# A change to a kernel

A Trainium2 kernel in raw Bass. Each change is traced through the code before it is run; then its result is given, and at the end why.

## The inputs

From the reference program:

~~~python
kernel_name = 'mk_gnn_ffn_d2_gnn_r32_2df3e9'
~~~

The reference program's inputs, by name, type and shape:

~~~text
x: float32 [3125, 256]
src: int32 [53125]
dst: int32 [53125]
edge_weight1: float32 [53125, 1]
L0_gnn_Wq: float32 [256, 256]
L0_gnn_Wk: float32 [256, 256]
L0_gnn_Wv: float32 [256, 256]
L0_gnn_Wp: float32 [256, 256]
L0_gnn_bp: float32 [256]
L0_gnn_ln1_g: float32 [256]
L0_gnn_ln1_b: float32 [256]
L0_gnn_ln2_g: float32 [256]
L0_gnn_ln2_b: float32 [256]
L0_gnn_W1: float32 [256, 1024]
L0_gnn_b1: float32 [1024]
L0_gnn_W2: float32 [1024, 256]
L0_gnn_b2: float32 [256]
L0_ffn_router_w: float32 [8, 256]
L0_ffn_w1: float32 [8, 256, 256]
L0_ffn_b1: float32 [8, 256]
L0_ffn_w2: float32 [8, 256, 256]
L0_ffn_b2: float32 [8, 256]
L1_gnn_W0: float32 [256, 256]
L1_gnn_b0: float32 [256]
L1_gnn_g0: float32 [256]
L1_gnn_beta0: float32 [256]
L1_gnn_W1: float32 [256, 256]
L1_gnn_b1: float32 [256]
L1_gnn_g1: float32 [256]
L1_gnn_beta1: float32 [256]
L1_ffn_Wr: float32 [256, 8]
L1_ffn_br: float32 [8]
L1_ffn_ln_g: float32 [8, 256]
L1_ffn_ln_b: float32 [8, 256]
L1_ffn_W1: float32 [8, 256, 1024]
L1_ffn_b1: float32 [8, 1024]
L1_ffn_W2: float32 [8, 1024, 256]
L1_ffn_b2: float32 [8, 256]
~~~

## The kernel

This version passes the check below. Parts that the changes do not touch are left out, as marked.

~~~python
import math
import numpy as np
import concourse.bass as bass
from concourse import mybir
from contextlib import ExitStack
F32 = mybir.dt.float32
I32 = mybir.dt.int32
ALU = mybir.AluOpType
ACT = mybir.ActivationFunctionType
AX = mybir.AxisListType
ALL_MAX = bass.bass_isa.ReduceOp.max
P = 128
N = 3125
D = 256
KD = D // P
# ... lines 16 to 25 left out
BT = 256
# ... lines 27 to 31 left out
VW = D + HEADS
# ... lines 33 to 75 left out
class Chain:
    def __init__(self, eng, sem):
        self.eng, self.sem, self.n = eng, sem, 0
    def __call__(self, ins):
        ins.then_inc(self.sem, 1)
        self.n += 1
        self.eng.wait_ge(self.sem, self.n)
def over_tiles(eng, step, count=NT):
    step(0, 0, 0, True, False)
    step(1, 1, 0, True, False)
    with eng.Fori(1, (count - 1) // 2) as i:
        step(2 * i, 0, i, False, False)
        step(2 * i + 1, 1, i, False, False)
    step(count - 1, 0, (count - 1) // 2, False, True)
# ... lines 90 to 109 left out
def wait_if(eng, sem, value):
    if not isinstance(value, int) or value > 0:
        eng.wait_ge(sem, value)
# ... lines 113 to 129 left out
def at(i, n=1):
    return bass.ds(i, n)
# ... lines 132 to 167 left out
        def sb(name, shape, dt=F32):
            return s.enter_context(nc.sbuf_tensor(name, shape, dt))
        def sem(name):
            return s.enter_context(nc.semaphore(name))
# ... lines 172 to 295 left out
def qkv(k):
# ... lines 297 to 299 left out
    with ExitStack() as s:
        def sb(name, shape, dt=F32):
            return s.enter_context(nc.sbuf_tensor(name, shape, dt))
        def sem(name):
            return s.enter_context(nc.semaphore(name))
        w = sb("qkv_w", [P, KD, 3 * D])
        hs = [sb(f"h_row{b}", [P, D]) for b in range(2)]
        hT = [sb(f"hT{b}", [P, KD, P]) for b in range(2)]
# ... lines 308 to 312 left out
        pT = [s.enter_context(nc.psum_tensor(f"p_hT{b}", [P, KD, P], F32)) for b in range(2)]
# ... lines 314 to 386 left out
        def _(act):
            act.activation(bound[:, 0:1], k["EPSC"][:], ACT.Sqrt)
            def copy_turned(n, b):
                act.wait_ge(turned, n + 1)
                wait_if(act, mm_done, n - 1)
                act.copy(hT[b][:], pT[b][:]).then_inc(hT_ready, 1)
# ... lines 393 to 405 left out
        def _(pe):
            def turn(n, b):
                pe.wait_ge(h_ready, n + 1)
                wait_if(pe, hT_ready, n - 1)
                for c in range(KD):
                    mm = pe.transpose(pT[b][:, c, :], hs[b][:, c * P:(c + 1) * P], ident)
                mm.then_inc(turned, 1)
            def step(n, b, i, first, last):
# ... lines 414 to 419 left out
                for out, lo, hi in ((pQ[b], 0, D), (pKV[b], D, 3 * D)):
                    for c in range(KD):
                        mm = pe.matmul(out[:, 0:hi - lo], hT[b][:, c, :], w[:, c, lo:hi], start=(c == 0),
                                       stop=(c == KD - 1))
# ... lines 424 to 427 left out
def sort_by_source(k):
# ... lines 429 to 431 left out
    with ExitStack() as s:
        def sb(name, shape, dt=F32):
            return s.enter_context(nc.sbuf_tensor(name, shape, dt))
        def sem(name):
            return s.enter_context(nc.semaphore(name))
# ... lines 437 to 454 left out
        for name in ("slots_in", "slots_out"):
            slots = a[name].rearrange("(p r) d -> p r d", p=P)
            count = slots.shape[1]
            fills += [slots[:, lo:min(lo + NT + 1, count), :] for lo in range(0, count, NT + 1)]
# ... lines 459 to 474 left out
        def _(dve):
# ... lines 476 to 502 left out
            for w in range(NT):
                ins = dve.scalar_tensor_tensor(out=cum[:, w, :], in0=cum[:, w, :], scalar=adj[:, w:w + 1],
                                               in1=oh[:, w, :], op0=ALU.add, op1=ALU.mult)
            link(ins)
# ... lines 507 to 534 left out
def attention_edges(k):
# ... lines 536 to 539 left out
    with ExitStack() as s:
        def sb(name, shape, dt=F32):
            return s.enter_context(nc.sbuf_tensor(name, shape, dt))
        def sem(name):
            return s.enter_context(nc.semaphore(name))
# ... lines 545 to 555 left out
        pT = [s.enter_context(nc.psum_tensor(f"p_turned{q}", [P, 4, P], F32)) for q in range(2)]
        pA = [s.enter_context(nc.psum_tensor(f"p_sums{b}", [P, 4 * P], F32)) for b in range(2)]
        kv_in = [k[f"kv_in{r}"] for r in range(RING)]
        idx_ready, bias_ready, tally = sem("idx_ready"), sem("bias_ready"), sem("tally")
# ... lines 560 to 574 left out
        def _(pool):
            def step(b, s, i, first):
# ... lines 577 to 581 left out
                pool.sem_inc(tally, 1)
                pool.tensor_copy(idx[p][:], k["SRC"][:, at(t, GT)]).then_inc(idx_ready, 1)
                pool.wait_ge(idx_ready, b + 1)
                for q in range(2):
                    r, u = 2 * s + q, 2 * b + q
                    wait_if(pool, wv_ready, u + 1 - RING)
                    pool.sem_inc(tally, 1)
# ... lines 589 to 593 left out
        def _(dve):
# ... lines 595 to 641 left out
            dve.sem_inc(acc_done, 2)
# ... lines 643 to 654 left out
        def _(act):
            def onehots(u, r, q):
                act.wait_ge(off_ready, u + 1)
                wait_if(act, oh_ready, u - 1)
                for j in range(2):
                    ins = act.activation(dist[q][:, j, :], iota, ACT.Square, bias=off[q][:, j:j + 1])
                ins.then_inc(dist_ready, 1)
                act.wait_ge(dist_ready, u + 1)
                wait_if(act, sums_ready, u - 3)
                act.activation(oh[r][:], dist[q][:], ACT.Relu, bias=C[:, C_ONES:C_ONES + 1],
                               scale=-1.0).then_inc(oh_ready, 1)
            def copy_turned(u, q):
                act.wait_ge(turned, u + 1)
                wait_if(act, q_ready, u - 1)
                act.copy(oht[q][:], pT[q][:, 0:2, :]).then_inc(oht_ready, 1)
            def step(b, s, i, first):
                p = s % 2
                for q in range(2):
# ... lines 673 to 676 left out
                    for j in range(2):
                        ins = act.activation(wv[q][:, j, D:VW], score[q][:, j, :], ACT.Exp,
                                             bias=bias[p][:, 2 * q + j:2 * q + j + 1])
                    ins.then_inc(exp_ready, 1)
# ... lines 681 to 690 left out
        def _(pe):
            def turn(u, r, q):
                pe.wait_ge(oh_ready, u + 1)
                wait_if(pe, oht_ready, u - 1)
                for j in range(2):
                    mm = pe.transpose(pT[q][:, j, :], oh[r][:, j, :], ident)
                mm.then_inc(turned, 1)
            def spread_q(u, q, w):
                pe.wait_ge(oht_ready, u + 1)
                wait_if(pe, score_ready, u - 1)
                for j in range(2):
                    mm = pe.matmul(pQ[q][:, j, 0:VW], oht[q][:, j, :], QX[:, at(w), :].squeeze(1), start=True,
# ... lines 703 to 731 left out
def attention_max(k):
# ... lines 733 to 735 left out
    with ExitStack() as s:
        def sb(name, shape, dt=F32):
            return s.enter_context(nc.sbuf_tensor("amax_" + name, shape, dt))
        def sem(name):
            return s.enter_context(nc.semaphore("amax_" + name))
# ... lines 741 to 745 left out
        pT = s.enter_context(nc.psum_tensor("amax_p_turned", [P, 4 * P], F32))
        pQ = s.enter_context(nc.psum_tensor("amax_p_q", [P, 4 * P], F32))
        pC = [s.enter_context(nc.psum_tensor(f"amax_p_cand{b}", [P, 4, P], F32)) for b in range(2)]
        idx_ready, tally, kv_in = sem("idx_ready"), sem("tally"), k["amax_kv_in"]
# ... lines 750 to 760 left out
        def _(pool):
            def tile(v, g, j):
                t, = table_values(nc, mybir.EngineType.Pool, k["GROUPS"], 2 * g, [ET])
                pool.wait_ge(tile_done, v + 1)
                pool.sem_inc(tally, 1)
                pool.tensor_copy(idx[:], k["SRC"][:, at(t + j)]).then_inc(idx_ready, 1)
                pool.wait_ge(idx_ready, v + 1)
                pool.sem_inc(tally, 1)
# ... lines 769 to 772 left out
        def _(dve):
            STEPS = 8
            def tile(v, g, j):
                def then(ins, n):
                    ins.then_inc(step, 1)
# ... lines 778 to 781 left out
                dve.sem_inc(oh_ready, 1)
                then(dve.tensor_scalar(pen[:], oh[:], -1.0, FAR, ALU.add, ALU.mult), 2)
                dve.wait_ge(turned, v + 1)
                dve.tensor_copy(oht[:], pT[:, 0:P]).then_inc(oht_ready, 1)
# ... lines 786 to 799 left out
                dve.sem_inc(tile_done, 1)
            dve.sem_inc(tile_done, 1)
            dve.memset(most[:], -FAR).then_inc(step, 1)
            dve.wait_ge(step, 1)
            dve.sem_inc(step, -1)
# ... lines 805 to 807 left out
        def _(pe):
            def tile(v, g, j):
                w, = table_values(nc, mybir.EngineType.PE, k["GROUPS"], 2 * g + 1, [NT])
                pe.wait_ge(oh_ready, v + 1)
                pe.transpose(pT[:, 0:P], oh[:], ident).then_inc(turned, 1)
                pe.wait_ge(oht_ready, v + 1)
                pe.matmul(pQ[:, 0:D], oht[:], QX[:, at(w), 0:D].squeeze(1), start=True, stop=True).then_inc(q_ready, 1)
# ... lines 815 to 819 left out
def attention_out(k):
    nc, a, C, X, ACC, R, ST = k["nc"], k["a"], k["C"], k["X"], k["ACC"], k["R"], k["ST"]
    ident = C[:, C_IDENT:C_IDENT + P]
    with ExitStack() as s:
        def sb(name, shape, dt=F32):
            return s.enter_context(nc.sbuf_tensor(name, shape, dt))
        def sem(name):
            return s.enter_context(nc.semaphore(name))
        w, bp = sb("proj_w", [P, KD, D]), sb("proj_b", [P, D])
        rec = sb("inv_weights", [P, NT + 1, HEADS])
        o = [sb(f"attn_rows{b}", [P, D]) for b in range(2)]
        oT = [sb(f"attn_turned{b}", [P, KD, P]) for b in range(2)]
        part = [sb(f"proj_part{b}", [P, D]) for b in range(2)]
        pT = [s.enter_context(nc.psum_tensor(f"p_attn_turned{b}", [P, 4, P], F32)) for b in range(2)]
# ... lines 834 to 838 left out
        block = s.enter_context(nc.Block())
        @block.gpsimd
        def _(pool):
            records(pool)
        @block.sync
        def _(sp):
            sp.dma_start(w[:], a["w_p"]).then_inc(w_in, 16)
            sp.dma_start(bp[:], a["rows0"][:, 0, :]).then_inc(w_in, 16)
        @block.vector
        def _(dve):
            link = Chain(dve, step_done)
            link(dve.tensor_scalar(rec[:], ACC[:, :, D:VW], 1e-37, None, ALU.max))
            link(dve.reciprocal(rec[:], rec[:]))
            def divide(n, b):
                wait_if(dve, turned, n - 1)
                dve.tensor_tensor(o[b][:].unsqueeze(1).rearrange("p o (h c) -> p o h c", c=HD),
                                  ACC[:, at(n), 0:D].rearrange("p o (h c) -> p o h c", c=HD),
                                  rec[:, at(n), :].unsqueeze(3).to_broadcast([P, 1, HEADS, HD]),
                                  ALU.mult).then_inc(o_ready, 1)
            def step(n, b, i, first, last):
                if not last:
                    divide(n + 2, b)
                dve.wait_ge(mm_done, n + 1)
                dve.scalar_tensor_tensor(out=part[b][:].unsqueeze(1), in0=X[:, at(n), :], scalar=column(k["RSTD"], n),
                                         in1=pO[b][:, 0:D].unsqueeze(1), op0=ALU.mult,
                                         op1=ALU.add).then_inc(part_ready, 1)
                dve.wait_ge(part_ready, n + 1)
                dve.scalar_tensor_tensor(out=R[:, at(n), :], in0=part[b][:].unsqueeze(1), scalar=column(k["NMR"], n),
                                         in1=bp[:].unsqueeze(1), op0=ALU.add, op1=ALU.add).then_inc(r_ready, 1)
                dve.wait_ge(r_ready, n + 1)
                dve.bn_stats(ST[:, at(n), :], R[:, at(n), :])
            divide(0, 0)
            divide(1, 1)
            dve.wait_ge(w_in, 32)
            over_tiles(dve, step)
        @block.scalar
        def _(act):
            def step(n, b, i, first, last):
                act.wait_ge(turned, n + 1)
                wait_if(act, mm_done, n - 1)
                act.copy(oT[b][:], pT[b][:, 0:KD, :]).then_inc(oT_ready, 1)
            over_tiles(act, step)
        @block.tensor
        def _(pe):
            def turn(n, b):
                pe.wait_ge(o_ready, n + 1)
                wait_if(pe, oT_ready, n - 1)
                for c in range(KD):
                    mm = pe.transpose(pT[b][:, c, :], o[b][:, c * P:(c + 1) * P], ident)
                mm.then_inc(turned, 1)
            def step(n, b, i, first, last):
                if not last:
                    turn(n + 1, 1 - b)
                pe.wait_ge(oT_ready, n + 1)
                wait_if(pe, part_ready, n - 1)
                for c in range(KD):
                    mm = pe.matmul(pO[b][:, 0:D], oT[b][:, c, :], w[:, c, :], start=(c == 0), stop=(c == KD - 1))
                mm.then_inc(mm_done, 1)
            turn(0, 0)
            pe.wait_ge(w_in, 32)
            over_tiles(pe, step)
def mlp_blocks(k, name, hidden, experts, affine):
    nc, a, C, R, ST = k["nc"], k["a"], k["C"], k["R"], k["ST"]
    ident = C[:, C_IDENT:C_IDENT + P]
    HC, BR = hidden // P, BT // P
    W1, W2 = 0, KD * hidden
    B1 = W2 + HC * D
    G, B, B2 = B1 + HC, B1 + HC + KD, B1 + HC + 2 * KD
    SIZE = B2 + D
    NPK = 2 if experts else 1
    NH = 3
    BLOCKS = -(-NT // BR)
    with ExitStack() as s:
        def sb(what, shape, dt=F32):
            return s.enter_context(nc.sbuf_tensor(name + what, shape, dt))
        def sem(what):
            return s.enter_context(nc.semaphore(name + what))
        pack = k["PACK"] if experts else [sb("_weights", [P, SIZE])]
        rows = [sb(f"_rows{b}", [P, BR, D]) for b in range(2)]
        tT = [sb(f"_turned{b}", [P, KD, BT]) for b in range(2)]
# ... lines 919 to 925 stand in the diff
              for b in range(2)]
        pack_in = k["PACK_IN"] if experts else [sem("_pack_in")]
        rows_in = [sem(f"_rows_in{b}") for b in range(2)]
# ... lines 929 to 935 stand in the diff
        records = part and store_records(k, s, part)
        block = s.enter_context(nc.Block())
        slots_in = a["slots_in"].rearrange("(j r p) d -> j p r d", p=P, r=BR)
        slots_out = a["slots_out"].rearrange("(j r p) d -> j p r d", p=P, r=BR)
        def over_blocks(eng, step):
            if experts:
                n = eng.value_load(k["EPAIRS"][0:1, 0:1], min_val=2, max_val=NBLK // 2)
                over_odd(eng, n, step)
                return n
            over_tiles(eng, step, BLOCKS)
        @block.sync
        def _(sp):
            if not experts:
                sp.dma_start(gb[:], a["rows0"][:, 1:3, :]).then_inc(gb_in, 16)
                sp.dma_start(pack[0][:], a["ffn"][0]).then_inc(pack_in[0], 16)
                return
            def load_rows(j, b, used):
                wait_if(sp, turned, used)
# ... lines 954 to 964 stand in the diff
                sp.dma_start(slots_out[at(j)].squeeze(0), y[b][:]).then_inc(y_out[b], 16)
            def step(j, b, i, first, last):
# ... lines 967 to 983 stand in the diff
            @block.gpsimd
            def _(pool):
                records(pool)
        @block.vector
        def _(dve):
            def prepare(j, b):
                if not experts:
                    wait_if(dve, fin, j - 1)
                    for r in range(BR):
                        ins = normalise(dve, k, rows[b][:, r, :].unsqueeze(1), R[:, at(BR * j + r), :], BR * j + r)
                    ins.then_inc(norm, 1)
                    dve.wait_ge(norm, j + 1)
                    wide = [P, BR, D]
                    dve.tensor_tensor(rows[b][:], rows[b][:], gb[:, 0, :].unsqueeze(1).to_broadcast(wide),
                                      ALU.mult).then_inc(scaled, 1)
                    dve.wait_ge(scaled, j + 1)
                    dve.tensor_tensor(rows[b][:], rows[b][:], gb[:, 1, :].unsqueeze(1).to_broadcast(wide),
                                      ALU.add).then_inc(rows_ready, 1)
            def copy_turned(j, b):
# ... lines 1003 to 1012 stand in the diff
            def step(j, b, i, first, last):
                if not last:
                    prepare(j + 1, 1 - b)
# ... lines 1016 to 1024 stand in the diff
                    ins.then_inc(y_ready, 1)
                else:
                    for r in range(BR):
                        ins = dve.tensor_tensor(y[b][:, r, :], pY[b][r][:, 0:D], rows[b][:, r, :], ALU.add)
                    ins.then_inc(y_ready, 1)
                    dve.wait_ge(y_ready, j + 1)
                    dve.tensor_tensor(R[:, at(BR * j, BR), :], y[b][:], bias2.unsqueeze(1).to_broadcast([P, BR, D]),
                                      ALU.add).then_inc(fin, 1)
                    dve.wait_ge(fin, j + 1)
                    for r in range(BR):
                        dve.bn_stats(ST[:, at(BR * j + r), :], R[:, at(BR * j + r), :])
            half = [0]
            if not experts:
                dve.wait_ge(gb_in, 16)
            prepare(0, 0)
            copy_turned(0, 0)
            if not experts:
                dve.wait_ge(pack_in[0], 16)
            over_blocks(dve, step)
        @block.scalar
        def _(act):
            def step(j, b, i, first, last):
                if not first:
                    act.wait_ge(y_done, j - 1)
                for h in range(HC):
                    c = h % NH
                    act.wait_ge(hidden_done, HC * j + h + 1)
                    act.activation(hid[b][:, h, :], pH[c][:, 0:BT], ACT.Gelu,
                                   bias=pack[b % NPK][:, B1 + h:B1 + h + 1]).then_inc(gelu_done, 1)
            act.activation(y[0][:, 0, 0:1], k["EPSC"][:], ACT.Gelu)
            over_blocks(act, step)
        @block.tensor
        def _(pe):
            def turn(j, b):
                if experts:
                    pe.wait_ge(rows_in[b], 16 * (half[0] + 1))
                else:
                    pe.wait_ge(rows_ready, j + 1)
                wait_if(pe, tT_ready, j)
                for r in range(BR):
                    for c in range(KD):
                        mm = pe.transpose(pT[:, c, r * P:(r + 1) * P], rows[b][:, r, c * P:(c + 1) * P], ident)
                mm.then_inc(turned, 1)
            def step(j, b, i, first, last):
                w = pack[b % NPK]
                if experts:
                    pe.wait_ge(pack_in[b], 16 * (i + 1))
                pe.wait_ge(tT_ready, j + 1)
                for h in range(HC):
                    c = h % NH
                    wait_if(pe, gelu_done, HC * j + h + 1 - (NH if h >= NH else 0) - (0 if h >= NH else h + 1))
                    for d in range(KD):
                        lo = W1 + d * hidden + h * P
                        mm = pe.matmul(pH[c][:, 0:BT], w[:, lo:lo + P], tT[b][:, d, :], start=(d == 0),
                                       stop=(d == KD - 1))
                    mm.then_inc(hidden_done, 1)
                if not last:
                    half[0] = i + b
                    turn(j + 1, 1 - b)
                wait_if(pe, y_ready, j - 1)
                for h in range(HC):
                    pe.wait_ge(gelu_done, HC * j + h + 1)
                    for r in range(BR):
                        mm = pe.matmul(pY[b][r][:, 0:D], hid[b][:, h, r * P:(r + 1) * P],
                                       w[:, W2 + h * D:W2 + (h + 1) * D], start=(h == 0), stop=(h == HC - 1))
                mm.then_inc(y_done, 1)
            half = [0]
            turn(0, 0)
            if not experts:
                pe.wait_ge(pack_in[0], 16)
            over_blocks(pe, step)
def ffn(k):
    nc, a, X, R, ST = k["nc"], k["a"], k["X"], k["R"], k["ST"]
    finish_ln(k, "1")
    mlp_blocks(k, "ffn", FFN, False, False)
    finish_ln(k, "2")
    with ExitStack() as s:
        gb = s.enter_context(nc.sbuf_tensor("ln2_rows", [P, 2, D], F32))
        gb_in, normed = s.enter_context(nc.semaphore("ln2_rows_in")), s.enter_context(nc.semaphore("normed"))
        step_done, x_ready = s.enter_context(nc.semaphore("ffn_step")), s.enter_context(nc.semaphore("ffn_x_ready"))
# ... lines 1105 to 1113 left out
        def _(act):
            for c, part in chunks_:
                for n in range(part.start, part.stop):
                    ins = act.activation(R[:, n, :], R[:, n, :], ACT.Identity, bias=k["NMR"][:, n:n + 1],
                                         scale=k["RSTD"][:, n:n + 1])
                ins.then_inc(normed, 1)
# ... lines 1120 to 1138 left out
def moe_route(k, layer):
# ... lines 1140 to 1143 left out
    with ExitStack() as s:
        def sb(name, shape, dt=F32):
            return s.enter_context(nc.sbuf_tensor(tag + name, shape, dt))
        def sem(name):
            return s.enter_context(nc.semaphore(tag + name))
        router, rbias = sb("w", [P, KD, NEXP]), sb("b", [P, NT * NEXP])
        tok = [sb(f"tok{b}", [P, D]) for b in range(2)]
        tT = [sb(f"tok_turned{b}", [P, KD, P]) for b in range(2)]
        lg, prob, cand, hit1, hit2 = (sb(n, byexp) for n in ("logits", "prob", "cand", "hit1", "hit2"))
        top = sb("top", [P, NT])
        m1, m2, rank, wsum = (sb(n, [P, NT]) for n in ("first", "second", "rank", "wsum"))
# ... lines 1155 to 1159 left out
        pT = [s.enter_context(nc.psum_tensor(f"{tag}p_turned{b}", [P, 4, P], F32)) for b in range(2)]
# ... lines 1161 to 1163 left out
        w_in, tok_ready, turned, tT_ready = sem("w_in"), sem("tok_ready"), sem("turned"), sem("tt_ready")
# ... lines 1165 to 1257 left out
        def _(act):
            def step(n, b, i, first, last):
                act.wait_ge(turned, n + 1)
                wait_if(act, mm_done, n - 1)
                act.copy(tT[b][:], pT[b][:, 0:KD, :]).then_inc(tT_ready, 1)
# ... lines 1263 to 1266 left out
        def _(pe):
            def turn(n, b):
                pe.wait_ge(tok_ready, n + 1)
                wait_if(pe, tT_ready, n - 1)
                for c in range(KD):
                    mm = pe.transpose(pT[b][:, c, :], tok[b][:, c * P:(c + 1) * P], ident)
                mm.then_inc(turned, 1)
            def step(n, b, i, first, last):
                if not last:
                    turn(n + 1, 1 - b)
                pe.wait_ge(tT_ready, n + 1)
                wait_if(pe, lg_ready, n - 1)
                for c in range(KD):
                    mm = pe.matmul(pL[b][:, 0:NEXP], tT[b][:, c, :], router[:, c, :], start=(c == 0),
                                   stop=(c == KD - 1))
# ... lines 1282 to 1304 left out
def moe_scatter(k, layer):
# ... lines 1306 to 1308 left out
    with ExitStack() as s:
        def sem(name):
            return s.enter_context(nc.semaphore(tag + name))
        rows = [s.enter_context(nc.sbuf_tensor(f"{tag}rows{b}", [P, D], F32)) for b in range(2)]
        idx = [s.enter_context(nc.sbuf_tensor(f"{tag}idx{b}", [P, TOPK], I32)) for b in range(2)]
        rows_ready, idx_ready, tally = sem("rows_ready"), sem("idx_ready"), sem("tally")
# ... lines 1315 to 1317 left out
        def _(sp):
            for b in range(2):
                e, = table_values(nc, mybir.EngineType.SP, k["BLOCKEXP"], b, [NEXP - 1])
                sp.dma_start(k["PACK"][b][:], a[f"experts{layer}"][at(e)].squeeze(0)).then_inc(k["PACK_IN"][b], 16)
# ... lines 1322 to 1330 left out
        def _(pool):
            def step(n, b, i, first, last):
# ... lines 1333 to 1335 left out
                pool.sem_inc(tally, 1)
                pool.tensor_copy(idx[b][:].unsqueeze(1), k["SLOT"][:, at(n), :]).then_inc(idx_ready, 1)
                pool.wait_ge(idx_ready, n + 1)
                pool.sem_inc(tally, 1)
# ... lines 1340 to 1345 left out
def moe_combine(k, layer):
    nc, a, X, ST = k["nc"], k["a"], k["X"], k["ST"]
    tag = f"combine{layer}_"
    with ExitStack() as s:
        def sem(name):
            return s.enter_context(nc.semaphore(tag + name))
# ... lines 1352 to 1355 left out
        idx_ready, tally, r_ready = sem("idx_ready"), sem("tally"), sem("r_ready")
# ... lines 1357 to 1360 left out
        def _(pool):
            def step(n, b, i, first, last):
                wait_if(pool, second_done, n - 3)
                pool.sem_inc(tally, 1)
                pool.tensor_copy(idx[b][:].unsqueeze(1), k["CSLOT"][:, at(n), :]).then_inc(idx_ready, 1)
                pool.wait_ge(idx_ready, n + 1)
                pool.sem_inc(tally, 1)
# ... lines 1368 to 1373 left out
        def _(dve):
            def step(n, b, i, first, last):
                dve.wait_ge(y_in[b], 32 * (i + 1))
                w = [k["W12"][:, at(n), j] for j in range(TOPK)]
                dve.scalar_tensor_tensor(out=sums[b][:, 0, :], in0=y[b][:, 0, :], scalar=w[0],
                                         in1=X[:, at(n), :].squeeze(1), op0=ALU.mult, op1=ALU.add).then_inc(first_done, 1)
# ... lines 1380 to 1409 left out
def moe(k, layer):
    nc = k["nc"]
    with ExitStack() as s:
# ... lines 1413 to 1419 left out
        size = k["a"][f"experts{layer}"].shape[2]
        k["PACK"] = [s.enter_context(nc.sbuf_tensor(f"pack{layer}_{b}", [P, size], F32)) for b in range(2)]
        k["PACK_IN"] = [s.enter_context(nc.semaphore(f"pack_in{layer}_{b}")) for b in range(2)]
        moe_scatter(k, layer)
        mlp_blocks(k, f"experts{layer}", (D, FFN)[layer], True, layer == 1)
# ... lines 1425 to 1429 left out
def store_records(k, stack, part):
    nc, first = k["nc"], sum(RBATCH[:part])
# ... lines 1432 to 1435 left out
    copied, tally = stack.enter_context(nc.semaphore(tag + "copied")), stack.enter_context(nc.semaphore(tag + "tally"))
    def program(pool):
        def step(j, b, i, fresh, last):
            lo = RB * first + RB * j
            if not fresh:
                pool.wait_ge(stored[b], 16 * RB * i)
                pool.sem_inc(tally, 1)
# ... lines 1443 to 1445 left out
            pool.sem_inc(tally, 1)
# ... lines 1447 to 1477 left out
def gnn_edges(k, layer):
    nc, a, C, AGG = k["nc"], k["a"], k["C"], k["AGG"]
    iota = C[:, C_IOTA:C_IOTA + P]
    HALF = STURN // 2
# ... lines 1482 to 1484 left out
    with ExitStack() as s:
        def sb(name, shape, dt=F32):
            return s.enter_context(nc.sbuf_tensor(tag + name, shape, dt))
        def sem(name):
            return s.enter_context(nc.semaphore(tag + name))
# ... lines 1490 to 1494 left out
        idx_ready, tally = sem("idx_ready"), sem("tally")
        rows_in = [k[f"agg{layer}_rows_in{r}"] for r in range(HALF)]
# ... lines 1497 to 1505 left out
        def _(pool):
            def step(i, first):
                for h in range(2):
                    if not first:
                        pool.wait_ge(mm_done, STURN * i - STURN + HALF * h + HALF)
                        pool.sem_inc(tally, 1)
                    pool.tensor_copy(idx[h][:], recs[:, at(STURN * i + HALF * h, HALF), 0]).then_inc(idx_ready, 1)
                    pool.wait_ge(idx_ready, 2 * i + h + 1)
                    pool.sem_inc(tally, 1)
                    for j in range(HALF):
                        r = HALF * h + j
                        pool.indirect_dma_start(rows[r][:, 0:D], None, a[f"xg{layer}"], bass.IndirectOffsetOnAxis(
                            ap=idx[h][:, j:j + 1], axis=0)).then_inc(rows_in[r // 2], 16)
            over_turns(pool, step)
        @block.vector
        def _(dve):
# ... lines 1522 to 1541 left out
            dve.sem_inc(acc_done, 2)
            if layer == 0:
                for r in range(STURN):
                    ins = dve.memset(rows[r][:, D:D + 1], 1.0)
                ins.then_inc(ones_ready, 1)
# ... lines 1547 to 1554 left out
        def _(pe):
            def step(i, first):
                for r in range(STURN):
                    if r % 2 == 0:
                        pe.wait_ge(rows_in[r // 2], 32 * i + 32)
# ... lines 1560 to 1566 left out
def gnn_nodes(k, layer):
# ... lines 1568 to 1570 left out
    with ExitStack() as outer:
        brows = outer.enter_context(nc.sbuf_tensor(tag + "brows", [P, 3, D], F32))
        with ExitStack() as s:
            def sb(name, shape, dt=F32):
                return s.enter_context(nc.sbuf_tensor(tag + name, shape, dt))
            def sem(name):
                return s.enter_context(nc.semaphore(tag + name))
            w, rec = sb("w", [P, KD, D]), sb("inv_degree", [P, NT + 1])
            z = [sb(f"z{b}", [P, D]) for b in range(2)]
            zT = [sb(f"z_turned{b}", [P, KD, P]) for b in range(2)]
            pT = [s.enter_context(nc.psum_tensor(f"{tag}p_turned{b}", [P, 4, P], F32)) for b in range(2)]
# ... lines 1582 to 1611 left out
            def _(act):
                def step(n, b, i, first, last):
                    act.wait_ge(turned, n + 1)
                    wait_if(act, mm_done, n - 1)
                    act.copy(zT[b][:], pT[b][:, 0:KD, :]).then_inc(zT_ready, 1)
                over_tiles(act, step)
            @block.tensor
            def _(pe):
                def turn(n, b):
                    pe.wait_ge(z_ready, n + 1)
                    wait_if(pe, zT_ready, n - 1)
                    for c in range(KD):
                        mm = pe.transpose(pT[b][:, c, :], z[b][:, c * P:(c + 1) * P], ident)
                    mm.then_inc(turned, 1)
                def step(n, b, i, first, last):
# ... lines 1627 to 1630 left out
                    for c in range(KD):
                        mm = pe.matmul(pO[b][:, 0:D], zT[b][:, c, :], w[:, c, :], start=(c == 0), stop=(c == KD - 1))
# ... lines 1633 to 1637 left out
        with ExitStack() as s:
            def sem(name):
                return s.enter_context(nc.semaphore(tag + name))
# ... lines 1641 to 1662 left out
            def _(act):
                def normed_chunk(part):
                    for n in range(part.start, part.stop):
                        ins = act.activation(R[:, n, :], R[:, n, :], ACT.Identity, bias=k["NMR"][:, n:n + 1],
                                             scale=k["RSTD"][:, n:n + 1])
                    ins.then_inc(normed, 1)
# ... lines 1669 to 1791 left out
~~~

## The check

Each version is built for the chip and then run in the instruction-level simulator with its race detector on. The run must end, and the outputs must be finite and agree with the reference within bounds. A version can fail by a data race, a semaphore race, a deadlock, NaN or inf, wrong values, a read of memory that it has not written, or a refusal by the build. The simulator fills memory that was never written with NaN and refuses most reads of bytes that still belong to an earlier tile.

## Change 1, to the kernel above

~~~diff
--- before.py
+++ after.py
@@ -919,7 +919,7 @@
         hid = [sb(f"_hidden{b}", [P, HC, BT]) for b in range(2)]
         y = [sb(f"_y{b}", [P, BR, D]) for b in range(2)]
         gb = None if experts else sb("_affine_rows", [P, 2, D])
-        scale = [sb(f"_scale{b}", [P, 2 * KD]) for b in range(2)]
+        rest = [sb(f"_rest{b}", [P, SIZE - G]) for b in range(2)] if experts else None
         pT = s.enter_context(nc.psum_tensor(name + "p_turned", [P, KD, BT], F32))
         pH = [s.enter_context(nc.psum_tensor(f"{name}p_hidden{c}", [P, 4 * P], F32)) for c in range(NH)]
         pY = [[s.enter_context(nc.psum_tensor(f"{name}p_y{b}{r}", [P, 4 * P], F32)) for r in range(BR)]
@@ -929,7 +929,7 @@
         rows_ready, turned, tT_ready = sem("_rows_ready"), sem("_turned_done"), sem("_tt_ready")
         hidden_done, gelu_done, y_done = sem("_hidden_done"), sem("_gelu_done"), sem("_y_done")
         y_ready, y_out, fin = sem("_y_ready"), [sem(f"_y_out{b}") for b in range(2)], sem("_finish")
-        scale_in = [sem(f"_scale_in{b}") for b in range(2)]
+        rest_in = [sem(f"_rest_in{b}") for b in range(2)]
         gb_in, norm, scaled = sem("_gb_in"), sem("_norm"), sem("_scaled")
         tally = sem("_tally")
         part = {"ffn": 2, "experts0": 4}.get(name)
@@ -954,11 +954,9 @@
                 sp.sem_inc(tally, 1)
                 sp.dma_start(rows[b][:], slots_in[at(j)].squeeze(0)).then_inc(rows_in[b], 16)
                 e, = table_values(nc, mybir.EngineType.SP, k["BLOCKEXP"], j, [NEXP - 1])
-                if affine:
-                    wait_if(sp, tT_ready, used)
-                    sp.sem_inc(tally, 1)
-                    sp.dma_start(scale[b][:], a[name][at(e), :, G:B2].squeeze(0)).then_inc(scale_in[b], 16)
                 return e
+            def load_rest(e, b):
+                sp.dma_start(rest[b][:], a[name][at(e), :, G:SIZE].squeeze(0)).then_inc(rest_in[b], 16)
             def store(j, b, ready):
                 sp.wait_ge(y_ready, ready)
                 sp.sem_inc(tally, 1)
@@ -967,17 +965,17 @@
                 e = load_rows(j, b, j - 1)
                 if not first:
                     sp.wait_ge(y_done, j - 1)
-                    sp.wait_ge(y_ready, j - 1)
                     sp.sem_inc(tally, 1)
-                    sp.dma_start(pack[b][:], a[name][at(e)].squeeze(0)).then_inc(pack_in[b], 16)
-                if not first:
+                    sp.dma_start(pack[b][:, 0:G], a[name][at(e), :, 0:G].squeeze(0)).then_inc(pack_in[b], 16)
                     store(j - 2, b, j - 1)
+                load_rest(e, b)
             n = over_blocks(sp, step)
-            load_rows(2 * n + 1, 1, 2 * n)
+            e = load_rows(2 * n + 1, 1, 2 * n)
             store(2 * n - 1, 1, 2 * n + 1)
             store(2 * n, 0, 2 * n + 1)
-            for landed, count in [(y_out[0], n + 1), (y_out[1], n), (rows_in[0], n + 1), (rows_in[1], n + 1)] + (
-                    [(scale_in[0], n + 1), (scale_in[1], n + 1)] if affine else []):
+            load_rest(e, 1)
+            for landed, count in [(y_out[0], n + 1), (y_out[1], n), (rows_in[0], n + 1), (rows_in[1], n + 1),
+                                  (rest_in[0], n + 1), (rest_in[1], n + 1)]:
                 sp.wait_ge(landed, 16 * count)
                 sp.sem_inc(tally, 1)
         if records:
@@ -1003,10 +1001,10 @@
                 dve.wait_ge(turned, j + 1)
                 wait_if(dve, hidden_done, HC * (j - 1))
                 if affine:
-                    dve.wait_ge(scale_in[b], 16 * (half[0] + 1))
+                    dve.wait_ge(rest_in[b], 16 * (half[0] + 1))
                     for c in range(KD):
-                        ins = dve.tensor_scalar(tT[b][:, c, :], pT[:, c, :], scale[b][:, c:c + 1],
-                                                scale[b][:, KD + c:KD + c + 1], ALU.mult, ALU.add)
+                        ins = dve.tensor_scalar(tT[b][:, c, :], pT[:, c, :], rest[b][:, c:c + 1],
+                                                rest[b][:, KD + c:KD + c + 1], ALU.mult, ALU.add)
                 else:
                     ins = dve.tensor_copy(tT[b][:], pT[:])
                 ins.then_inc(tT_ready, 1)
@@ -1016,9 +1014,9 @@
                     half[0] = i + b
                     copy_turned(j + 1, 1 - b)
                 dve.wait_ge(y_done, j + 1)
-                bias2 = pack[b % NPK][:, B2:B2 + D]
+                bias2 = rest[b][:, B2 - G:] if experts else pack[0][:, B2:]
                 if experts:
-                    dve.wait_ge(pack_in[b], 16 * (i + 1))
+                    dve.wait_ge(rest_in[b], 16 * (i + 1))
                     wait_if(dve, y_out[b], 16 * i if not first else 0)
                     for r in range(BR):
                         ins = dve.tensor_tensor(y[b][:, r, :], pY[b][r][:, 0:D], bias2, ALU.add)
~~~

### Trace

1. The hunks in the diff's order.
 - Buffers: `scale[b]` [P, 2*KD] = [P, 4] goes. `rest[b]` [P, SIZE-G] comes, for experts only. With KD = 2 and D = 256, SIZE-G = 2+2+256 = 260 floats.
 - Semaphores: `scale_in` becomes `rest_in`.
 - SP `load_rows`: the affine scale load goes with its wait `wait_if(sp, tT_ready, used)`. `load_rest(e, b)` appears and carries no wait of its own.
 - SP `step`: `sp.wait_ge(y_ready, j - 1)` before the pack load goes. The pack load shrinks to columns 0:G. `load_rest(e, b)` runs last.
 - SP tail: `load_rows`, two stores, then `load_rest(e, 1)`. The final waits gain `rest_in`.
 - DVE `copy_turned`: waits on `rest_in[b]` and reads `rest[b]`.
 - DVE `step`: `bias2` comes from `rest[b][:, B2 - G:]`, with a wait on `rest_in[b]` in place of `pack_in[b]`.

2. Shapes. G = B1+HC and B = G+KD, so scale sits at rest columns 0:2 and shift at 2:4. B2-G = 4, so `rest[b][:, 4:]` is 256 wide. The DMA source `a[name][at(e), :, G:SIZE].squeeze(0)` is [P, 260] and matches its destination. The dense path has `rest = None`, and Python takes `pack[0][:, B2:]` there, also D wide. SP returns early for the dense path, and `copy_turned` touches `rest` only under `affine`. Legality holds: the scalars are [P, 1] SBUF operands, and `pT` is the only PSUM tensor input.

3. Space. The two `rest` buffers take 2*260*4 = 2080 bytes per partition, against 32 for `scale`. FFN and the other residents are in lines left out, so no total can be formed; growth is 2 KiB.

4. Does anything still read pack columns G:SIZE? PE reads W1 and W2, up to B1. ACT reads `B1 + h`, below G. DVE now reads `rest` in expert mode. Blocks 0 and 1 get the full pack from `moe_scatter`, so their columns 0:G are written as well.

5. The removed y_ready wait in front of the pack load. For j = 2, SP waits y_done >= 1. PE posts that after block 0's second matmuls, which had waited for `gelu_done` through HC. Block 0's weight reads by PE and bias reads by ACT are therefore complete. DVE no longer reads pack, so the removed wait protected nothing that is left.

6. Can `load_rest` overwrite live data? For j = 0 and j = 1 the slots are fresh. For j = 2, slot 0, `store(0, 0, 1)` comes first on the same SP queue and waits y_ready >= 1. DVE posts 1 after block 0's bias adds, and its `copy_turned(0, 0)` precedes those. Middle trip, j = 7, slot 1: the store waits y_ready >= 6, which is block 5's adds, and block 5 was the previous user. That also covers the removed tT_ready wait. The reload is ordered in the main steps.

7. Counts. `copy_turned(0, 0)` uses half = 0 and needs 16. In step(1, 1, 0), half = 1 and block 2 needs 32 on `rest_in[0]`, its second load. In step(4, 0, 2), half = 2 and block 5 needs 48 on `rest_in[1]`, filled by blocks 1, 3, 5. The bias wait, 16*(i+1), matches. Each slot has one load in flight, since the previous one was consumed before y_ready allowed the next. That meets the Trainium skill's DMA page, which warns that two DMAs in flight on one semaphore can fill a count early.

8. Does the later position of `load_rest` close a cycle in a middle step? For j = 7, SP needs y_ready >= 6, posted at the end of DVE step 5. DVE asks for rest of block 7 in `copy_turned(7, 1)`, inside step 6, after that increment. The y_done >= 6 that SP needs is PE's end of step 5. PE step 5 needs `tT_ready` for block 5, which is older. No cycle here.

9. The tail, with n = 2. SP steps run j = 0 to 4, as the y_out counts n+1 = 3 and n = 2 show. Then comes `load_rows(5, 1, 4)`, waiting turned >= 4, which is fine. Next is `store(3, 1, 5)`, waiting y_ready >= 5, i.e. block 4's adds. Only after it and `store(4, 0, 5)` does SP issue `load_rest(e, 1)`, which would bring `rest_in[1]` from 32 to 48.

10. What does DVE do in step(4, 0, 2)? If `last` is false there, it sets half = 2 and calls `copy_turned(5, 1)`. In the affine layer that waits `rest_in[1]` >= 16*(2+1) = 48. This precedes `dve.wait_ge(y_done, j + 1)`, the adds, and the y_ready increment to 5. SP waits for y_ready 5 before the load, while DVE waits for the load before y_ready 5. That is a cycle.

11. Is `last` false in that step? `over_odd` lies in lines 90 to 109, left out. The printed tail loads rows for block 2n+1, which is never stored and never has a pack load. PE would use them only through `turn(j + 1, 1 - b)` under `if not last`. The old code likewise loaded that block's scale, before the stores, where only `copy_turned(2n+1, 1)` would read it. Both loads make sense when the last expert step passes `last` as false. If it were true, they would be dead work, DVE would never ask for 48, and the tail would complete. The printed evidence points to false without proving it.

12. Layer 0 has `affine` false, so `copy_turned(2n+1, 1)` takes `tensor_copy` and needs no rest. Its tail finishes: the stores go out, then `load_rest`, then the final waits. Only the second expert layer is exposed.

13. Weighing. Shapes, counts, overwrite order and the narrower pack load hold. The one serious place is the tail: the extra block's rest load sits behind stores that wait for y_ready = 2n+1, while DVE's look-ahead copy needs that load first. Given the look-ahead in the final step, the hang is certain on every schedule. The doubt is the unseen `last` argument. The forecast is a deadlock in the affine expert layer.

Verdict before the run: it deadlocks (chance of passing: 24 in 100).

### Result

The version deadlocked.

~~~text
DeadlockException: Deadlock detected!
simulate(): machine quiescent with 7 timeline(s) still parked — deadlock:
  Core 0: DVE waits for SP, SP waits for DVE.
  The program has branches, so an instruction said to be still to come may never run.
  Core 0: DVE is stuck at I-9403 (TensorScalarPtr, kernel.py:1006): experts1_rest_in1 (Sem175) is 224 and must be >= 240. SP I-9300 (DMACopy, kernel.py:959) would add 16, but comes 7 instructions after I-9279, where SP is stuck.
  Core 0: SP is stuck at I-9279 (EventSemaphore, just before kernel.py:963): experts1_y_ready (Sem161) is 28 and must be >= 29. DVE I-9395 (TensorTensor, kernel.py:1022) adds 1 on each pass of its loop, and DVE is stuck in that loop at I-9403; 1 more instruction would add to it.
  Core 0: ACT is stuck at I-9916 (EventSemaphore): barrier_Pool_Activation_PE_DVE_SP_release (Sem97) is 0 and must be >= 1. PL I-9925 (EventSemaphore, just before kernel.py:1363) would add 4, but comes 1 instruction after I-9924, where PL is stuck; 1 more instruction would add to it.
  Core 0: PE is stuck at I-9918 (EventSemaphore): barrier_Pool_Activation_PE_DVE_SP_release (Sem97) is 0 and must be >= 1. PL I-9925 (EventSemaphore, just before kernel.py:1363) would add 4, but comes 1 instruction after I-9924, where PL is stuck; 1 more instruction would add to it.
  Core 0: PL is stuck at I-9924 (EventSemaphore): barrier_Pool_Activation_PE_DVE_SP_gather (Sem96) is 2 and must be >= 4. PE I-10224 (Drain) would add 1, but comes 1 instruction after I-9918, where PE is stuck; 5 more instruct
~~~

## Trying a fix

Step 10 found this cycle. With n = 14, DVE's look-ahead `copy_turned(29, 1)` has `rest_in1` at 224 and needs 240. SP's `store(27, 1, 29)` has `y_ready` at 28 and needs 29. Block 27 needs only 28. The message is cut inside the Pool line.

~~~diff
--- before.py
+++ after.py
@@ -972,7 +972,7 @@
             n = over_blocks(sp, step)
             e = load_rows(2 * n + 1, 1, 2 * n)
-            store(2 * n - 1, 1, 2 * n + 1)
+            store(2 * n - 1, 1, 2 * n)
+            load_rest(e, 1)
             store(2 * n, 0, 2 * n + 1)
-            load_rest(e, 1)
             for landed, count in [(y_out[0], n + 1), (y_out[1], n), (rows_in[0], n + 1), (rows_in[1], n + 1),
                                   (rest_in[0], n + 1), (rest_in[1], n + 1)]:
~~~

At `y_ready` = 2n, block 2n-1 has finished its bias adds, so `y[1]` may be stored and `rest[1]` overwritten. DVE has already posted that count when it asks for the last rest load, so the cycle opens. Counts and space stay the same, and both `rest_in` totals remain n + 1. The remaining risk is a later race or value fault that the deadlock hid; the orderings recounted for pack and rest make that small. Chance of passing: 92 in 100.

The patched version passed the check.

The run confirms that the patched tail completes and the outputs agree; it was not run on a chip. The patch cures the fault: the last rest load no longer follows a wait that DVE can satisfy only after that load. It adds no order, since the slot 1 store now waits for one count less, and gives up no part of the change. The main step's `store(j - 2, b, j - 1)` already uses the matching count and needs no mending.

## Why change 1 failed

The deciding rule comes from the code: a load must not sit behind a wait that is satisfied only after its consumer has had that load. Before the change, the tail was protected because `load_rows` issued the scale load itself, ahead of both stores. The bias came from the pack, which has no reload in the tail. The semaphore waits are real instructions, so a chip would hang too. The Trainium skill's page on debugging hangs lists unsatisfiable semaphore waits as a cause.

The trace in hindsight. The forecast of a deadlock was right. Steps 9 and 10 decided it, and their arithmetic for n = 2 carries over to the real n.

Step 11 rested on `over_odd`, whose lines are left out, and inferred that `last` is false in the final expert step. The message settles this, since DVE is stuck in the look-ahead's `tensor_scalar`. Step 12's claim that only the affine layer is exposed fits the message, which names the `experts1` semaphores. Step 3 left the space total open; the build accepted the version. The patched version keeps the shapes and the main-step order that steps 2 and 4 to 8 cleared.

To carry over. When a load moves behind a wait, such as that of a store in a loop's tail, put that trip's semaphore values into both engines' waits, and check that the consumer does not need that load, in a look-ahead for example, before it posts the count waited for.
